# A change to a kernel

A Trainium2 kernel in raw Bass. Each change is traced through the code before it is run; then its result is given, and at the end why.

## The inputs

From the reference program:

~~~python
kernel_name = 'mk_recurrent_d1_jaxref_r4_6bab86'
~~~

The reference program's inputs, by name, type and shape:

~~~text
L0_attn_x: float32 [2, 2048, 256]
L0_attn_in_proj_w: float32 [1024, 256]
L0_attn_conv_w: float32 [512, 4]
L0_attn_conv_b: float32 [512]
L0_attn_x_proj_w: float32 [48, 512]
L0_attn_dt_proj_w: float32 [512, 16]
L0_attn_dt_proj_b: float32 [512]
L0_attn_A_log: float32 [512, 16]
L0_attn_D: float32 [512]
L0_attn_out_proj_w: float32 [256, 512]
L0_attn_mlp_w1: float32 [1024, 256]
L0_attn_mlp_w2: float32 [256, 1024]
L0_ffn_gate_w: float32 [256, 8]
L0_ffn_gate_b: float32 [8]
L0_ffn_w1: float32 [8, 256, 1024]
L0_ffn_b1: float32 [8, 1024]
L0_ffn_w2: float32 [8, 1024, 256]
L0_ffn_b2: float32 [8, 256]
~~~

## The kernel

This version passes the check below. Parts that the changes do not touch are left out, as marked.

~~~python
from contextlib import ExitStack
import concourse.bass as bass
from concourse import mybir
F32 = mybir.dt.float32
I32 = mybir.dt.int32
ALU = mybir.AluOpType
ACT = mybir.ActivationFunctionType
AX_X = mybir.AxisListType.X
P = 128
BATCH, SEQ, DM = 2, 2048, 256
DI = 2 * DM
NS = 16
RK = 16
XD = RK + 2 * NS
TAPS = 4
NE, HID = 8, 1024
BT = 512
NB = BATCH * SEQ // BT
NT = BT // P
AT = NB * NT
KC = DM // P
DC = DI // P
HC = HID // P
SLOTS = 256
TILES = (2 * BATCH * SEQ + NE * (SLOTS - 1)) // SLOTS
ZTILES = TILES + 1
# ... lines 27 to 34 left out
P_XPROJ = P_GATE + KC * NE
P_END = P_XPROJ + DC * XD
W1_COLS = KC * HID + HC
# ... lines 38 to 44 stand in the diff
           "DT0": 42, "DT1": 44, "DT2": 46, "DT3": 48, "SPE": 49, "SPL": 50, "DTA0": 51, "DTU0": 51,
           "DTA1": 54, "DTU1": 54}
STEPS_C = {"YE0": 38, "YE1": 38, "LOADN": 60, "Z0": 41, "Z1": 45,
# ... lines 48 to 66 stand in the diff
def events():
    out = [[] for _ in range(NK + 2 * BASE_STEP + 200)]
    for k in range(NK):
        out[k].append(("S", "STEP", k))
    for g in range(NB):
        out[1 + R_STEP * g] += [("R", "TX%d0" % g, None), ("R", "TX%d1" % g, None)]
        out[1 + R_STEP * g + R_STEP].append(("R", "LG%d" % g, None))
    for i in range(8):
        out[R_AT + i + (i > 3)].append(("R", "RO%d" % i, None))
# ... lines 76 to 83 stand in the diff
        for name, at in STEPS_A.items():
# ... lines 85 to 91 stand in the diff
    out[M_FROM].append(("M", "START", None))
    spent = 0
    for k in range(M_FROM, M_TO):
# ... lines 95 to 99 left out
    return [(k, *e) for k, slot in enumerate(out) for e in sorted(slot, key=lambda e: rank[e[0]])]
EVENTS = events()
def program(engine):
# ... lines 103 to 109 stand in the diff
        table[key] = (bank, count[bank])
        count[bank] += 1
    for kind, name, i in PROLOGUE + program("pe"):
# ... lines 113 to 119 stand in the diff
            take(key, 1 if name[3] == "0" else 3)
        elif key == ("R", "LG0", None):
            take(("R", "LG", None), 2)
        elif kind == "R" and name == "BL":
            take(key, 3)
        elif kind == "M" and name == "START":
# ... lines 126 to 131 stand in the diff
USES = bank_uses()
def mamba_moe(nc, x, params, weights, w_dt, moe1, moe2, moe_b2, gate_b, mlp, out, bc_rows, xn_rows, s_rows,
              slot_x, slot_y):
    with ExitStack() as ctx:
        def sb(name, shape, dtype=F32):
            return ctx.enter_context(nc.sbuf_tensor(name, shape, dtype))
        def sem(name):
            return ctx.enter_context(nc.semaphore(name))
# ... lines 140 to 142 left out
        w_out = wts[:, KC * 2 * DI:].rearrange("p (k n) -> p k n", k=DC)
        wdt = sb("wdt", [RK, DI])
        wm = sb("wm", [P, KC * HID + HC * DM])
# ... lines 146 to 164 stand in the diff
        xb = sb("xb", [P, NT, DM])
        xc = sb("xc", [P, 2, DC, BT])
        dt = sb("dt", [P, 2, DC, BT])
        dtu = sb("dtu", [P, 2, DC, BT])
        xdT = sb("xdT", [XD, BT])
        th = sb("th", [P, 2, BT])
        halo = sb("halo", [P, 2, DC, TAPS - 1])
        carry = sb("carry", [P, 2, NS * DC])
# ... lines 173 to 179 stand in the diff
        ms = sb("ms", [P, AT])
        cms = sb("cms", [P, NT])
        croot = sb("croot", [P, NT])
        eps = sb("eps", [P, 1])
        slots = sb("slots", [P, 2, AT], I32)
        gates = sb("gates", [P, 2, AT])
        eid = sb("eid", [P, ZTILES], I32)
        cmp, tie = wm[:, 0:AT * NE * NE], wm[:, AT * NE * NE:2 * AT * NE * NE]
        xs_flat = xs[:, :, :, :].rearrange("p b r d -> p (b r d)")
        ys_flat = ys[:, :, :, :].rearrange("p b r d -> p (b r d)")
        xsT_flat = xsT[:, :, :].rearrange("p k t -> p (k t)")
        xnT = (th, ys_flat.rearrange("p (k t) -> p k t", k=KC))
        AE = AT * NE
        lg, prob, rank, sel = (xs_flat[:, i * AE:(i + 1) * AE] for i in range(4))
# ... lines 194 to 202 left out
        ends = x1_flat[:, ENDS:ENDS + NE]
        base_ = x1_flat[:, BASE:BASE + NE]
        steps = x1_flat[:, STEPS:STEPS + 16]
# ... lines 206 to 215 stand in the diff
        params_in = sem("params_in")
        wm_in = sem("wm_in")
        consts = sem("consts")
        full_ = [sem("full%d" % i) for i in range(4)]
        free_ = [sem("free%d" % i) for i in range(4)]
        x_in = [sem("x_in%d" % g) for g in range(NB)]
# ... lines 222 to 227 left out
        zero_out = sem("zero_out")
        router = sem("router")
        router_exp = sem("router_exp")
        routed = sem("routed")
        scattered = sem("scattered")
        xa_in = sem("xa_in")
# ... lines 234 to 239 left out
        b_out = sem("b_out")
# ... lines 241 to 245 left out
        cb_in = [sem("cb_in%d" % i) for i in range(4)]
        decay_ready = sem("decay_ready")
        dbu_ready = sem("dbu_ready")
        scanned = sem("scanned")
        hc_ready = sem("hc_ready")
        carried = sem("carried")
        summed = sem("summed")
        y_acc = sem("y_acc")
        y_free = sem("y_free")
# ... lines 255 to 262 left out
        s_out = sem("s_out")
        w1_in = sem("w1_in")
        w2_in = sem("w2_in")
        xs_in = [sem("xs_in0"), sem("xs_in1")]
# ... lines 267 to 277 stand in the diff
        xn_t = xn_rows.rearrange("(m p t) d -> m p (t d)", p=P, t=NT)
        s_t = s_rows.rearrange("(m p t) d -> m p (t d)", p=P, t=NT)
        slot_x_t = slot_x.rearrange("(i p r) d -> i p (r d)", p=P, r=2)
# ... lines 281 to 285 left out
        def flat3(ap):
            return ap.rearrange("p t d -> p (t d)")
        def bank(key):
            return prod[:, USES[key][0], :]
        def full(eng, key):
            b, u = USES[key]
            eng.wait_ge(full_[b], u + 1)
        def free(eng, key):
            b, u = USES[key]
            if u:
                eng.wait_ge(free_[b], u)
        def read_out(eng, key):
            b, u = USES[key]
            eng.wait_ge(free_[b], u + 1)
        def is_full(key):
# ... lines 301 to 307 stand in the diff
            return xn_all[:, g * NT:(g + 1) * NT, :]
        def unit(v):
            return v // (2 * NS), v // NS % 2, v % NS
# ... lines 311 to 326 stand in the diff
                for norm in L_AFTER.get(name, ()):
                    do("L", norm, None)
            do("S", "FIRST", None)
# ... lines 330 to 333 left out
        def _(sp):
            sp.dma_start(x_dst(0), x_t[0, 0]).then_inc(x_in[0], 16)
# ... lines 336 to 339 left out
            for g in range(1, NB):
                sp.dma_start(x_dst(g), x_t[g // 2, g % 2]).then_inc(x_in[g], 16)
            def load_first(i):
                e = sp.value_load(eid[0:1, i:i + 1], min_val=0, max_val=NE - 1)
                sp.dma_start(w1[:, :], moe1[bass.ds(e, 1)].rearrange("a p n -> p (a n)")).then_inc(w1_in, 16)
            def load_second(i):
# ... lines 346 to 352 stand in the diff
                n, h, s = unit(v)
                if h == 0 and s == 0:
                    sp.wait_ge(b_out, n * 16 + 16)
                if v >= 4:
                    sp.wait_ge(dbu_ready, v - 3)
                sp.dma_start(bb[:, v % 4, :], bc_rows[n * 2 * NS + s, :].partition_broadcast(P)).then_inc(bb_in[v % 4], 16)
            def load_c(v):
                n, h, s = unit(v)
                if h == 0 and s == 0:
                    sp.wait_ge(b_out, n * 16 + 16)
                if v >= 4:
# ... lines 364 to 375 stand in the diff
                        load_c(i // 2 + 2)
                elif kind == "L" and name == "XN":
                    for g in range(NB):
                        sp.wait_ge(xn_ready, g * NT + NT)
                        sp.dma_start(xn_t[g], flat3(xn_all[:, g * NT:(g + 1) * NT, :])).then_inc(xn_out, 16)
                elif kind == "R" and name == "RO7":
                    sp.wait_ge(routed, 2)
                    sp.dma_start(wm[:, :], mlp).then_inc(wm_in, 16)
                elif kind == "A" and name == "LOADX" and i >= 1:
# ... lines 385 to 414 stand in the diff
                        load_first(0)
                        load_rows(0)
# ... lines 417 to 421 left out
                    elif name == "NEXT" and i < TILES - 1:
                        full(sp, ("M", "DN1", i))
                        load_second(i + 1)
# ... lines 425 to 431 stand in the diff
        @block.gpsimd
        def _(pool):
            def iota(dst, pattern, cm=0):
                nc.gpsimd.iota(dst, pattern, base=0, channel_multiplier=cm,
                               allow_small_or_imprecise_dtypes=True).then_inc(consts, 1)
            nc.gpsimd.memset(ident[:, :], 0.0).then_inc(consts, 1)
            nc.gpsimd.memset(below[:, :], 0.0).then_inc(consts, 1)
            nc.gpsimd.memset(earlier, 0.0).then_inc(consts, 1)
            nc.gpsimd.memset(seg, 1.0).then_inc(consts, 1)
# ... lines 441 to 443 left out
            nc.gpsimd.affine_select(out=below[:, :], in_=below[:, :], compare_op=ALU.is_ge, fill=1.0,
                                    base=0, pattern=[[-1, P]], channel_multiplier=1).then_inc(consts, 1)
            e3 = earlier.rearrange("p (e f) -> p e f", e=NE)
            nc.gpsimd.affine_select(out=e3, in_=e3, compare_op=ALU.is_ge, fill=1.0,
                                    base=0, pattern=[[-1, NE], [1, NE]], channel_multiplier=0).then_inc(consts, 1)
            nc.gpsimd.memset(seg.rearrange("p (e t) -> p e t", e=NE)[:, :, 0:1], 0.0).then_inc(consts, 1)
            nc.gpsimd.memset(ones[:, :], 1.0).then_inc(consts, 1)
            nc.gpsimd.memset(zeros, 0.0).then_inc(consts, 1)
            iota(steps, [[SLOTS, 16]])
# ... lines 453 to 464 stand in the diff
                        out=slot_x, out_offset=bass.IndirectOffsetOnAxis(ap=slots[:, k, j:j + 1], axis=0),
                        in_=xn_all[:, j, :], in_offset=None).then_inc(scattered, 16)
            def form(v):
                n, h, s = unit(v)
                if s == 0:
                    pool.wait_ge(dtu_ready, 2 * n + h + 1)
                pool.wait_ge(bb_in[v % 4], 16 * (v // 4) + 16)
                if v >= 3:
                    pool.wait_ge(scanned, 2 * (v - 3) + 2)
                b = bb[:, v % 4, :].rearrange("p (a t) -> p a t", a=1).broadcast_to([P, 2, BT])
# ... lines 475 to 489 stand in the diff
                    pool.wait_ge(ln_done, 2 * i + q + 1)
                    nc.gpsimd.tensor_tensor(dt[:, p, 2 * q:2 * q + 2, :], dt[:, p, 2 * q:2 * q + 2, :],
                                            dtu[:, p, 2 * q:2 * q + 2, :], ALU.add).then_inc(dt_ready, 1)
                elif kind == "A" and name[:3] == "DTU":
                    p, q = i % 2, int(name[3])
                    pool.wait_ge(dt_ready, 2 * i + q + 1)
                    read_out(pool, (kind, "IN2", i))
# ... lines 497 to 519 stand in the diff
        @block.scalar
        def _(act):
            act.wait_ge(stats, NORM_STEPS)
            nc.scalar.activation(roots[:, :, 0:NT], roots[:, :, 0:NT], ACT.Sqrt).then_inc(ln_root, 1)
# ... lines 524 to 526 left out
            nc.scalar.mul(neg_a, neg_a, -1.0).then_inc(neg_a_ready, 1)
# ... lines 528 to 541 left out
            def do(kind, name, i):
# ... lines 543 to 547 left out
                elif kind == "A":
                    p = i % 2
                    key = (kind, name, i)
                    if name == "XR":
                        if i == 0:
                            act.wait_ge(ln_root, 1)
                            act.wait_ge(xn_ready, NT)
                        else:
# ... lines 556 to 563 stand in the diff
                        if k == 0 and i >= 2:
                            full(act, ("C", "Z3", i - 2))
                        full(act, key)
                        nc.scalar.copy(xrT[:, p, k, :], bank(key)).then_inc(*is_free(key))
                    elif name == "HALO":
                        if i >= 1:
                            act.wait_ge(conv, i * DC * (TAPS - 1))
                        else:
                            act.wait_ge(consts, CONSTS)
# ... lines 573 to 624 left out
                elif kind == "C":
# ... lines 626 to 637 left out
                    elif name == "NORM":
                        act.wait_ge(c_inv, i + 1)
                        for t in range(NT):
                            last = nc.scalar.mul(xb[:, t, :], x1[:, t, :], croot[:, t:t + 1])
# ... lines 642 to 645 left out
                    elif name[:2] == "M1":
                        full(act, key)
                        nc.scalar.activation(th[:, USES[key][0], :], bank(key), ACT.Tanh, scale=0.5).then_inc(m_tanh, 1)
                elif kind == "L" and name == "ROOT":
                    act.wait_ge(stats, 2 * NORM_STEPS + 2 * (NB - 2))
                    nc.scalar.activation(roots[:, :, NT:], roots[:, :, NT:], ACT.Sqrt).then_inc(ln_root, 1)
                elif kind == "R" and name[:2] == "TX":
                    g, k = int(name[2]), int(name[3])
                    key = (kind, name, None)
                    full(act, key)
                    nc.scalar.copy(xnT[g % 2][:, k, :], bank(key)).then_inc(*is_free(key))
# ... lines 657 to 671 stand in the diff
                            key = ("M", "START", r)
                            full(act, key)
                            nc.scalar.copy(xsT[:, :, r:SLOTS:2], bank(key)[:, 0:KC * P].rearrange("p (k t) -> p k t", k=KC)
                                           ).then_inc(*is_free(key))
                        return
                    key = (kind, name, i)
                    if name[:2] == "UP":
                        pair = int(name[2])
                        full(act, key)
                        for j in range(2):
                            hc = 2 * pair + j
                            last = nc.scalar.activation(hid[:, 0, hc, :], bank(key)[:, j * SLOTS:(j + 1) * SLOTS],
# ... lines 684 to 703 left out
        def _(pe):
            pe.wait_ge(params_in, 64)
            pe.wait_ge(consts, CONSTS)
            def products(dst, lhs, rhs, n):
                for k in range(n):
                    last = pe.matmul(dst, lhs(k), rhs(k), start=(k == 0), stop=(k == n - 1))
                return last
            def transposes(dst, pieces):
                for j, src in enumerate(pieces):
                    last = pe.transpose(dst[:, j * P:j * P + P], src, ident[:, :])
                return last
            def do(kind, name, i):
                key = (kind, name, i)
                if kind == "A" and key in USES:
                    p = i % 2
                    dst = bank(key)
                    if name[:2] == "TR":
                        k = int(name[2])
# ... lines 722 to 728 stand in the diff
                            read_out(pe, (kind, "TR0", i))
                            read_out(pe, (kind, "TR1", i))
                        free(pe, key)
                        last = products(dst, lambda k: w_in[:, k, c * P:c * P + P], lambda k: xrT[:, p, k, :], KC)
                    elif name[:2] == "XD":
# ... lines 734 to 738 left out
                        last = products(dst[0:XD, 0:256], lambda c: par[:, P_XPROJ + c * XD:P_XPROJ + c * XD + XD],
                                        lambda c: xc[:, p, c, q * 256:q * 256 + 256], DC)
                    else:
                        c = int(name[2])
                        if c == 0:
                            read_out(pe, (kind, "XD0", i))
                            read_out(pe, (kind, "XD1", i))
# ... lines 746 to 765 stand in the diff
                    pe.wait_ge(xn_ready, g * NT + NT)
                    free(pe, key)
                    transposes(bank(key), [xn_all[:, g * NT + j, k * P:k * P + P] for j in range(NT)]).then_inc(*is_full(key))
                elif kind == "R" and name[:2] == "LG":
# ... lines 770 to 773 left out
                    for t in range(g * NT, g * NT + NT):
                        j = t - g * NT
                        last = products(bank(key)[:, t * NE:t * NE + NE], lambda k: xnT[g % 2][:, k, j * P:j * P + P],
# ... lines 777 to 831 left out
                elif kind == "M" and key in USES:
                    dst = bank(key)
                    if name[:2] == "UP":
# ... lines 835 to 843 left out
                        for r in range(2):
                            hc = 2 * pair + r
                            last = products(dst[:, r * SLOTS:(r + 1) * SLOTS], lambda k: w1v[:, k, hc * P:hc * P + P],
                                            lambda k: xsT[:, k, :], KC)
                    elif name == "MT":
                        pe.wait_ge(xs_in[(i + 1) % 2], 16 * ((i + 1) // 2) + 16)
                        free(pe, key)
                        last = transposes(dst, [xs[:, (i + 1) % 2, r, k * P:k * P + P] for k in range(KC) for r in range(2)])
                    else:
                        r = int(name[2])
# ... lines 854 to 864 stand in the diff
        def _(dve):
            count = [0]
# ... lines 867 to 870 left out
            def token_stats(g):
                dve.wait_ge(x_in[g], 16)
                for t in range(NT):
                    last = nc.vector.bn_stats(st[:, g * NT + t, :], xn_all[:, g * NT + t, :])
                norm_step(last)
                for t in range(NT):
                    last = nc.vector.bn_aggr(mv[:, g * NT + t, :], st[:, g * NT + t, :])
# ... lines 878 to 896 left out
            def step(ins):
                done[0] += 1
                ins.then_inc(router, 1)
                dve.wait_ge(router, done[0])
# ... lines 901 to 915 left out
            def route(piece):
# ... lines 917 to 967 left out
                elif piece == 7:
                    step(nc.vector.tensor_tensor(ecmp.rearrange("p (t e) -> p t e", e=NE), over_e(ti, ZTILES),
# ... lines 970 to 975 stand in the diff
            def do(kind, name, i):
                if kind == "L":
# ... lines 978 to 986 left out
                elif kind == "S" and name == "STEP":
# ... lines 988 to 990 left out
                    if s == 0 and c == 0 and h == 0 and n >= 2:
                        dve.wait_ge(carried, (n - 1) * BASE_STEP)
                    dve.wait_ge(decay_ready, k + 1)
                    dve.wait_ge(dbu_ready, v + 1)
# ... lines 995 to 1005 stand in the diff
                    if name[:2] == "CV":
                        c = int(name[2])
# ... lines 1008 to 1011 left out
                        for k in range(TAPS - 1):
# ... lines 1013 to 1015 left out
                            nc.vector.scalar_tensor_tensor(out=acc, in0=xpad[:, c, k:k + BT], scalar=w, in1=acc,
                                                           op0=ALU.mult, op1=ALU.add).then_inc(conv, 1)
                    elif name[:2] == "SL":
                        c = int(name[2])
# ... lines 1020 to 1025 stand in the diff
                elif kind == "C":
                    p = i % 2
# ... lines 1028 to 1034 stand in the diff
                    elif name[0] == "Z":
                        c = int(name[1])
                        dve.wait_ge(z_tanh, i * DC + c + 1)
                        nc.vector.scalar_tensor_tensor(out=bank(key), in0=th[:, USES[key][0], :], scalar=1.0,
                                                       in1=bank(key), op0=ALU.add, op1=ALU.mult).then_inc(z_silu, 1)
                        dve.wait_ge(z_silu, i * DC + c + 1)
                        dve.wait_ge(y_free, i * DC + c + 1)
# ... lines 1042 to 1054 left out
                    elif name[:2] == "M1":
                        q, pair = int(name[2]), int(name[3])
                        if q == 0 and pair == 0:
                            dve.wait_ge(scattered, 16 * 2 * AT)
                        dve.wait_ge(m_tanh, i * HC + q * (HC // 2) + pair + 1)
# ... lines 1060 to 1062 left out
                        ).then_inc(*is_free(key))
                    elif name[:2] == "M2":
                        q, r = int(name[2]), int(name[3])
                        full(dve, key)
# ... lines 1067 to 1086 stand in the diff
    from concourse.bass_utils import run_bass_kernel_spmd
    def a(name):
        return np.asarray(inputs[name])
    def rows(m):
# ... lines 1091 to 1112 left out
        return nc.dram_tensor(name, shape, F32, kind="Internal").ap()
# ... lines 1114 to 1118 left out
~~~

## The check

Each version is built for the chip and then run in the instruction-level simulator with its race detector on. The run must end, and the outputs must be finite and agree with the reference within bounds. A version can fail by a data race, a semaphore race, a deadlock, NaN or inf, wrong values, a read of memory that it has not written, or a refusal by the build. The simulator fills memory that was never written with NaN and refuses most reads of bytes that still belong to an earlier tile.

## Change 1, to the kernel above

~~~diff
--- before.py
+++ after.py
@@ -38,7 +38,8 @@
 NK = NB * NS * DC
 NV = NK // 2
 BASE_STEP = NS * DC
-ADDS = [n > 0 for n in range(NB)]
+GROUPS = [((1,) * NS,) * 2] + [((4,) * 4,) * 2] * (NB - 2) + [((4,) * 4, (2,) * 8)]
+HX = 6
 STEPS_A = {"LOADX": 0, "XR": 7, "TR0": 9, "TR1": 11, "HALO": 11, "IN0": 13, "CV0": 15, "TH0": 16, "SL0": 17,
            "IN1": 19, "CV1": 21, "TH1": 22, "SL1": 23, "IN2": 25, "CV2": 27, "TH2": 28, "SL2": 29,
            "IN3": 31, "CV3": 33, "TH3": 34, "SL3": 35, "HKEEP": 35, "XD0": 37, "XD1": 39, "BOUT": 40,
@@ -48,19 +49,50 @@
            "YE2": 70, "YE3": 70, "Z2": 71, "Z3": 74, "OUT0": 77, "OUT1": 79, "RMS": 81, "RCP": 82, "NORM": 82,
            "T10": 84, "T11": 86, "M100": 88, "M101": 90, "M102": 92, "M103": 94, "M200": 97, "M201": 99,
            "M110": 102, "M111": 104, "M112": 106, "M113": 108, "M210": 111, "M211": 113, "STORE": 115}
-L_AFTER = {"XR": ("L1", "L2"), "IN3": ("L3",), "CV0": ("L4",), "CV1": ("L5",), "CV2": ("L6",), "CV3": ("L7",),
-           "HKEEP": ("ROOT",), "DTU1": ("XN",)}
+L_AFTER = {"XR": ("L1", "L2", "L3", "L4"), "SL3": ("L5", "L6", "L7"), "HKEEP": ("ROOT",), "DTU1": ("XN",)}
+FIRST_A = ["LOADX", "XR", "TR0", "TR1", "HALO", "IN0", "IN1", "IN2", "IN3", "CV0", "TH0", "CV1", "TH1", "SL0", "CV2", "TH2",
+           "SL1", "CV3", "TH3", "SL2", "SL3", "HKEEP", "XD0", "XD1", "BOUT", "DT0", "DT1", "DT2", "DT3", "SPE", "SPL",
+           "DTA0", "DTU0", "DTA1", "DTU1"]
 R_STEP, R_AT = 1, 10
 M_WORK = ["UP0", "UP1", "UP2", "UP3", "MT", "DN0", "DN1", "NEXT"]
-M_FROM, M_TO = 56, NK
-D_FROM, D_STEP = NK + 12, 6
+M_FROM, M_TO = 52, NK - 38
+D_STEPS = [{"GA": M_TO + 2 + 8 * g, "MX": M_TO + 11 + 8 * g} for g in range(5)] + [
+    {"GA": NK + 2, "MX": NK + 16}, {"GA": NK + 10, "MX": NK + 36}, {"GA": NK + 16, "MX": NK + 48, "FI": NK + 52}]
 COST = {"UP": 4, "MT": 1, "DN": 9, "TR": 1, "IN": 4, "XD": 4, "DT": 2, "Z": 4, "OU": 8, "T1": 1,
         "M1": 4, "M2": 8}
 LATER = {"act": {"R": 1, "M": 1, "C": 1, "A": 1}, "dve": {"M": 1, "C": 1, "A": 0}, "pool": {"Y": 1, "A": 1},
          "pe": {"Y": 4}, "sp": {"M": 2}}
+def y_units():
+    units, q = [], 0
+    for n in range(NB):
+        for sizes in GROUPS[n]:
+            for size in sizes:
+                units += [(q, j, size) for j in range(size)]
+                q += 1
+    return units
+Y_UNIT = y_units()
+Y_GROUPS = Y_UNIT[-1][0] + 1
+LAST_UNIT = {q: v for v, (q, j, size) in enumerate(Y_UNIT)}
+FIRST_UNIT = {q: v for v, (q, j, size) in enumerate(Y_UNIT) if j == 0}
+def adds_before(v):
+    return sum(1 for u in range(v) if Y_UNIT[u][1])
+def y_buffers():
+    free, table, back = [(-1, i, None) for i in range(HX)], [], []
+    for v, (q, j, size) in enumerate(Y_UNIT):
+        free += [e for e in back if e[0] <= 2 * v + 99]
+        back = []
+        free.sort(key=lambda e: e[0])
+        at, buf, what = free.pop(0)
+        table.append((buf, what))
+        if j:
+            back.append((2 * v + 4, buf, ("summed", adds_before(v) + 1)))
+        if j == size - 1:
+            back.append((2 * v + 6, table[FIRST_UNIT[q]][0], ("y_acc", q + 1)))
+    return table
+HX_OF = y_buffers()
 def cost(kind, name):
     if kind == "Y":
-        return 4
+        return 4 if name == "ACC" else 0
     if kind not in "MAC" or name[:3] in ("DTA", "DTU"):
         return 0
     return COST.get(name[:2], COST.get(name[:1], 0))
@@ -76,8 +108,11 @@
     out[R_AT + 4].append(("R", "BL", None))
     for t in range(AT):
         out[R_AT + 9 + t].append(("R", "SC%d" % t, None))
-    for w in range(NV // 2):
-        out[4 * w + 3].append(("Y", "SUM", w))
+    for v in range(NV):
+        if Y_UNIT[v][1]:
+            out[2 * v + 1].append(("Y", "ADD", v))
+        if Y_UNIT[v][1] == Y_UNIT[v][2] - 1:
+            out[2 * v + 1].append(("Y", "ACC", Y_UNIT[v][0]))
     for n in range(NB):
         for name, at in STEPS_C.items():
             out[n * BASE_STEP + at].append(("C", name, n))
@@ -85,7 +120,12 @@
             if n + 1 < NB:
                 out[n * BASE_STEP + at].append(("A", name, n + 1))
     for g in range(NB):
-        out[D_FROM + D_STEP * g if g < NB - 1 else NK + BASE_STEP].append(("D", None, g))
+        at = D_STEPS[g]
+        out[at["GA"]] += [("D", "LD", g), ("D", "GA", g), ("D", "GT", g)]
+        out[at["MX"]] += [("D", "MX0", g), ("D", "MX1", g)]
+        fi = at.get("FI", at["MX"] + 1)
+        out[fi] += [("D", "FI0", g), ("D", "FI1", g)]
+        out[fi + 1].append(("D", "ST", g))
     work = [(w, t) for t in range(TILES) for w in M_WORK]
     other = [sum(cost(kind, name) for kind, name, i in slot) for slot in out]
     total = sum(cost("M", w) for w, t in work) + sum(other[M_FROM:M_TO])
@@ -103,7 +143,7 @@
     later = LATER.get(engine, {})
     return [e for k, q, e in sorted((k + later.get(kind, 0), q, (kind, name, i))
                                     for q, (k, kind, name, i) in enumerate(EVENTS))]
-PROLOGUE = [("A", name, 0) for name in STEPS_A]
+PROLOGUE = [("A", name, 0) for name in FIRST_A]
 def bank_uses():
     count, table, toggle = [0] * 4, {}, 0
     def take(key, bank):
@@ -113,7 +153,7 @@
         key = (kind, name, i)
         first = kind == "A" and i == 0
         if kind == "A" and name[:2] in ("TR", "IN", "XD", "DT") and name[:3] not in ("DTA", "DTU"):
-            take(key, int(name[2]) % 2 if first else 0)
+            take(key, int(name[2]) if first else 0)
         elif kind == "C" and name[:2] in ("Z0", "Z1", "Z2", "Z3", "OU", "T1", "M1", "M2"):
             take(key, int(name[-1]) % 2 if i == NB - 1 and name not in ("Z0", "Z1") else 1)
         elif kind == "R" and name[:2] == "TX":
@@ -126,6 +166,9 @@
             take(("M", "START", 0), 2)
             take(("M", "START", 1), 3)
         elif kind == "M" and name != "NEXT" and key != ("M", "MT", TILES - 1):
+            take(key, 2 + toggle)
+            toggle = 1 - toggle
+        elif kind == "D" and name in ("GT", "MX0", "MX1"):
             take(key, 2 + toggle)
             toggle = 1 - toggle
     return table
@@ -146,19 +189,17 @@
         wm1 = wm[:, 0:KC * HID].rearrange("p (k n) -> p k n", k=KC)
         wm2 = wm[:, KC * HID:].rearrange("p (k n) -> p k n", k=HC)
         ident = sb("ident", [P, P])
-        ones = sb("ones", [P, P])
-        below = sb("below", [P, P])
+        gmat = sb("gmat", [P, AT * NE])
+        ones, below = gmat[:, 0:P], gmat[:, P:2 * P]
         late = sb("late", [P, 2 * HC * SLOTS + W1_COLS + HC * DM])
         hid = late[:, 0:2 * HC * SLOTS].rearrange("p (b k t) -> p b k t", b=2, k=HC)
         w1 = late[:, 2 * HC * SLOTS:2 * HC * SLOTS + W1_COLS]
         w2 = late[:, 2 * HC * SLOTS + W1_COLS:].rearrange("p (k n) -> p k n", k=HC)
         xn_all = late[:, 0:AT * DM].rearrange("p (t d) -> p t d", t=AT)
         w1v = w1[:, 0:KC * HID].rearrange("p (k n) -> p k n", k=KC)
-        b2pad = sb("b2pad", [P, DM])
         xs = sb("xs", [P, 2, 2, DM])
         xsT = sb("xsT", [P, KC, SLOTS])
         ys = sb("ys", [P, 2, 2, DM])
-        xa = sb("xa", [P, NT, DM])
         x1 = sb("x1", [P, NT, DM])
         xrT = sb("xrT", [P, 2, KC, BT])
         xpad = sb("xpad", [P, DC, TAPS - 1 + BT])
@@ -173,7 +214,7 @@
         bb = sb("bb", [P, 4, BT])
         cb = sb("cb", [P, 4, BT])
         dbu = sb("dbu", [P, 3, 2, BT])
-        hxc = sb("hxc", [P, 4, 2, BT])
+        hxc = sb("hxc", [P, HX, 2, BT])
         st = sb("st", [P, AT, 6])
         mv = sb("mv", [P, AT, 2])
         roots = sb("roots", [P, 2, AT])
@@ -206,10 +247,15 @@
         ti = x1_flat[:, TI:TI + ZTILES]
         ef = x1_flat[:, EF:EF + ZTILES]
         ecmp = x1_flat[:, 384:384 + ZTILES * NE]
-        zeros = xb[:, :, :].rearrange("p t d -> p (t d)")
+        zeros = xc[:, 1, 0:2, :].rearrange("p c t -> p (c t)")
         ZROWS = NT * P
-        gy = dt[:, :, :, :].rearrange("p b c t -> p (b c t)").rearrange("p (b k t d) -> p b k t d", b=2, k=2, t=NT)
-        sx = dtu[:, :, :, :].rearrange("p b c t -> p (b c t)").rearrange("p (b k t d) -> p b k t d", b=2, k=2, t=NT)
+        gy = [w.rearrange("p (k t d) -> p k t d", k=2, t=NT) for w in
+              (w1[:, 0:KC * HID], late[:, 2 * HC * SLOTS + W1_COLS:])]
+        sx = [w.rearrange("p (k t d) -> p k t d", k=2, t=NT) for w in
+              (late[:, 0:HC * SLOTS], dtu[:, 0, :, :].rearrange("p c t -> p (c t)"))]
+        diag = [w.rearrange("p (k t m) -> p k t m", k=2, t=NT) for w in (xs_flat, ys_flat)]
+        gate_t = xdT[0:NE, :]
+        b2 = xsT[0:NE, 0, :]
         state = ctx.enter_context(nc.psum_tensor("state", [P, 2, BT], F32))
         ysum = ctx.enter_context(nc.psum_tensor("ysum", [P, 2, BT], F32))
         prod = ctx.enter_context(nc.psum_tensor("prod", [P, 4, BT], F32))
@@ -267,11 +313,10 @@
         ys_out = [sem("ys_out0"), sem("ys_out1")]
         gathered = [sem("gathered0"), sem("gathered1")]
         sx_in = [sem("sx_in0"), sem("sx_in1")]
-        d_scaled = sem("d_scaled")
-        d_mixed = sem("d_mixed")
+        b2_in = sem("b2_in")
+        d_diag = sem("d_diag")
         d_gate = sem("d_gate")
         d_prod = sem("d_prod")
-        d_ready = sem("d_ready")
         stored = [sem("stored0"), sem("stored1")]
         x_t = x.rearrange("(b h t p) d -> h b p t d", b=BATCH, t=NT, p=P)
         out_t = out.rearrange("(b h t p) d -> h b p t d", b=BATCH, t=NT, p=P)
@@ -301,7 +346,7 @@
             return full_[USES[key][0]], 1
         def is_free(key):
             return free_[USES[key][0]], 1
-        CONSTS = 16
+        CONSTS = 15
         NORM_STEPS = 7
         neg_a = par[:, P_ALOG:P_ALOG + NS * DC]
         def x_dst(g):
@@ -311,16 +356,6 @@
         def col(k):
             n, h, s = unit(k // 2)
             return s * DC + 2 * h + k % 2
-        def store(sp, g):
-            sp.wait_ge(d_ready, g + 1)
-            sp.dma_start(out_t[g // 2, g % 2], sx[:, g % 2, 0]).then_inc(stored[g % 2], 16)
-        def finish(dve, g):
-            b = g % 2
-            dve.wait_ge(d_gate, g + 1)
-            dve.wait_ge(sx_in[b], 32 * (g // 2 + 1))
-            nc.vector.tensor_tensor(sx[:, b, 0], sx[:, b, 0], gy[:, b, 0], ALU.mult).then_inc(d_prod, 1)
-            dve.wait_ge(d_prod, g + 1)
-            nc.vector.tensor_tensor(sx[:, b, 0], sx[:, b, 0], sx[:, b, 1], ALU.add).then_inc(d_ready, 1)
         def walk(engine, do):
             for kind, name, i in PROLOGUE:
                 do(kind, name, i)
@@ -346,7 +381,6 @@
                 e = sp.value_load(eid[0:1, i:i + 1], min_val=0, max_val=NE - 1)
                 sp.dma_start(w2[:, :, :].rearrange("p k n -> p (k n)"),
                              moe2[bass.ds(e, 1)].rearrange("a p n -> p (a n)")).then_inc(w2_in, 16)
-                sp.dma_start(b2pad[0:1, :], moe_b2[bass.ds(e, 1)]).then_inc(w2_in, 16)
             def load_rows(i):
                 sp.dma_start(xs[:, i % 2, :, :].rearrange("p r d -> p (r d)"), slot_x_t[i]).then_inc(xs_in[i % 2], 16)
             def load_b(v):
@@ -364,12 +398,13 @@
                     sp.wait_ge(hc_ready, 2 * (v - 3))
                 sp.dma_start(cb[:, v % 4, :], bc_rows[n * 2 * NS + NS + s, :].partition_broadcast(P)).then_inc(cb_in[v % 4], 16)
             def do(kind, name, i):
-                if kind == "S" and name == "FIRST":
+                key = (kind, name, i)
+                if key == ("A", "BOUT", 0):
                     for v in range(3):
                         load_b(v)
                     for v in range(2):
                         load_c(v)
-                elif kind == "S" and i % 2 == 0:
+                elif kind == "S" and name == "STEP" and i % 2 == 0:
                     if i // 2 + 3 < NV:
                         load_b(i // 2 + 3)
                     if i // 2 + 2 < NV:
@@ -385,30 +420,36 @@
                     if i == 1:
                         sp.wait_ge(xn_out, 16 * NB)
                     full(sp, ("A", "TR1", i - 1))
-                    sp.dma_start(flat3(xa[:, :, :]), xn_t[i]).then_inc(xa_in, 16)
+                    if i >= 3:
+                        full(sp, ("C", "T11", i - 3))
+                    sp.dma_start(flat3(xb[:, :, :]), xn_t[i]).then_inc(xa_in, 16)
                 elif kind == "C" and name == "LOADN":
                     if i == 0:
                         sp.wait_ge(routed, 2)
                     else:
                         sp.wait_ge(s_out, i * 16)
                     sp.dma_start(flat3(x1[:, :, :]), xn_t[i]).then_inc(x1_in, 16)
-                elif kind == "C" and name == "STORE":
+                elif kind == "C" and name == "STORE" and i < NB - 1:
                     read_out(sp, ("C", "M210", i))
                     read_out(sp, ("C", "M211", i))
                     sp.dma_start(s_t[i], flat3(x1[:, :, :])).then_inc(s_out, 16)
-                elif kind == "D":
-                    g = i
-                    if g == 0:
-                        sp.wait_ge(scanned, NK)
-                        sp.wait_ge(s_out, 16 * (NB - 1))
-                    if g == NB - 1:
-                        sp.wait_ge(s_out, 16 * NB)
-                    if g >= 2:
-                        sp.wait_ge(stored[g % 2], 16 * (g // 2))
-                    sp.dma_start(flat3(sx[:, g % 2, 0]), s_t[g]).then_inc(sx_in[g % 2], 16)
-                    sp.dma_start(sx[:, g % 2, 1], x_t[g // 2, g % 2]).then_inc(sx_in[g % 2], 16)
-                    if g >= 1:
-                        store(sp, g - 1)
+                elif kind == "D" and name == "LD":
+                    if i == 0:
+                        for b in range(2):
+                            sp.wait_ge(ys_out[b], 16 * ((TILES + 1 - b) // 2))
+                        sp.dma_start(b2, moe_b2).then_inc(b2_in, 16)
+                    if i == 1:
+                        sp.wait_ge(dbu_ready, (NB - 1) * 2 * NS)
+                    if i >= 2:
+                        sp.wait_ge(stored[i % 2], 16 * (i // 2))
+                    sp.dma_start(sx[i % 2][:, 1], x_t[i // 2, i % 2]).then_inc(sx_in[i % 2], 16)
+                    if i < NB - 1:
+                        sp.wait_ge(s_out, 16 * (i + 1))
+                        sp.dma_start(flat3(sx[i % 2][:, 0]), s_t[i]).then_inc(sx_in[i % 2], 16)
+                elif kind == "D" and name == "ST":
+                    read_out(sp, (kind, "MX0", i))
+                    read_out(sp, (kind, "MX1", i))
+                    sp.dma_start(out_t[i // 2, i % 2], sx[i % 2][:, 0]).then_inc(stored[i % 2], 16)
                 elif kind == "M":
                     if name == "START":
                         sp.wait_ge(scattered, 16 * 2 * AT)
@@ -425,7 +466,6 @@
                         if i < TILES - 2:
                             load_rows(i + 2)
             walk("sp", do)
-            store(sp, NB - 1)
             for b in range(2):
                 sp.wait_ge(stored[b], 16 * NB // 2)
                 sp.wait_ge(ys_out[b], 16 * ((TILES + 1 - b) // 2))
@@ -453,12 +493,8 @@
             iota(ti, [[1, ZTILES]])
             nc.gpsimd.memset(halo[:, :, :, :], 0.0).then_inc(consts, 1)
             nc.gpsimd.memset(carry[:, :, :], 0.0).then_inc(consts, 1)
-            nc.gpsimd.memset(b2pad[:, :], 0.0).then_inc(consts, 1)
             nc.gpsimd.memset(eps[:, :], RMS_EPS).then_inc(consts, 1)
             pool.wait_ge(consts, CONSTS)
-            for i in range(ZTILES * SLOTS // ZROWS):
-                pool.dma_start(slot_x[i * ZROWS:(i + 1) * ZROWS, :].rearrange("(p t) d -> p (t d)", p=P),
-                               zeros).then_inc(zero_out, 16)
             def scatter(j):
                 for k in range(2):
                     pool.indirect_dma_start(
@@ -475,15 +511,19 @@
                 nc.gpsimd.tensor_tensor(dbu[:, v % 3, :, :], dtu[:, n % 2, 2 * h:2 * h + 2, :], b,
                                         ALU.mult).then_inc(dbu_ready, 1)
             def do(kind, name, i):
-                if kind == "S" and name == "FIRST":
-                    form(0)
-                    form(1)
-                elif kind == "S" and i % 2 == 0 and i // 2 + 2 < NV:
+                if kind == "S" and name == "STEP" and i % 2 == 0 and i // 2 + 2 < NV:
                     form(i // 2 + 2)
-                elif kind == "Y" and ADDS[i // NS]:
-                    pool.wait_ge(hc_ready, 4 * i + 4)
-                    a = 2 * (i % 2)
-                    nc.gpsimd.tensor_tensor(hxc[:, a, :, :], hxc[:, a, :, :], hxc[:, a + 1, :, :],
+                elif kind == "A" and name == "HKEEP" and i == 0:
+                    pool.wait_ge(x_in[NB - 1], 16)
+                    for z in range(ZTILES * SLOTS // ZROWS):
+                        pool.dma_start(slot_x[z * ZROWS:(z + 1) * ZROWS, :].rearrange("(p t) d -> p (t d)", p=P),
+                                       zeros).then_inc(zero_out, 16)
+                elif kind == "Y" and name == "ADD":
+                    to, piece = HX_OF[FIRST_UNIT[Y_UNIT[i][0]]][0], HX_OF[i][0]
+                    pool.wait_ge(hc_ready, 2 * i + 2)
+                    if Y_UNIT[i][1] > 1:
+                        pool.wait_ge(summed, adds_before(i))
+                    nc.gpsimd.tensor_tensor(hxc[:, to, :, :], hxc[:, to, :, :], hxc[:, piece, :, :],
                                             ALU.add).then_inc(summed, 1)
                 elif kind == "A" and name[:3] == "DTA":
                     p, q = i % 2, int(name[3])
@@ -497,23 +537,25 @@
                     read_out(pool, (kind, "IN3", i))
                     nc.gpsimd.tensor_tensor(dtu[:, p, 2 * q:2 * q + 2, :], dt[:, p, 2 * q:2 * q + 2, :],
                                             xc[:, p, 2 * q:2 * q + 2, :], ALU.mult).then_inc(dtu_ready, 1)
+                    if i == 0 and q == 0:
+                        form(0)
+                        form(1)
                 elif kind == "R" and name[:2] == "SC":
                     if name == "SC0":
                         pool.wait_ge(routed, 2)
                         pool.wait_ge(zero_out, 16 * (ZTILES * SLOTS // ZROWS))
                     scatter(int(name[2:]))
-                elif kind == "D":
+                elif kind == "D" and name == "GA":
                     g = i
                     if g == 0:
-                        pool.wait_ge(scanned, NK)
                         for b in range(2):
                             pool.wait_ge(ys_out[b], 16 * ((TILES + 1 - b) // 2))
                     if g >= 2:
-                        pool.wait_ge(d_prod, g - 1)
+                        full(pool, (kind, "MX1", g - 2))
                     for t in range(NT):
                         for k in range(2):
                             pool.indirect_dma_start(
-                                out=gy[:, g % 2, k, t, :], out_offset=None, in_=slot_y,
+                                out=gy[g % 2][:, k, t, :], out_offset=None, in_=slot_y,
                                 in_offset=bass.IndirectOffsetOnAxis(ap=slots[:, k, g * NT + t:g * NT + t + 1], axis=0)
                             ).then_inc(gathered[g % 2], 16)
             walk("pool", do)
@@ -556,8 +598,8 @@
                             act.wait_ge(ln_root, 2)
                             act.wait_ge(xa_in, i * 16)
                         for t in range(NT):
-                            rows = xn_all[:, t, :] if i == 0 else xa[:, t, :]
-                            last = nc.scalar.mul(xa[:, t, :], rows, roots[:, 1, i * NT + t:i * NT + t + 1])
+                            rows = xn_all[:, t, :] if i == 0 else xb[:, t, :]
+                            last = nc.scalar.mul(xb[:, t, :], rows, roots[:, 1, i * NT + t:i * NT + t + 1])
                         last.then_inc(xr_ready, 1)
                     elif name[:2] == "TR":
                         k = int(name[2])
@@ -657,15 +699,30 @@
                 elif kind == "R" and name == "RO0":
                     act.wait_ge(router, 3)
                     nc.scalar.activation(lg, lg, ACT.Exp).then_inc(router_exp, 1)
-                elif kind == "D":
+                elif kind == "D" and name == "GA":
                     g = i
-                    act.wait_ge(gathered[g % 2], 16 * 2 * NT * (g // 2 + 1))
-                    for t in range(NT):
-                        j = g * NT + t
-                        last = nc.scalar.mul(gy[:, g % 2, 0, t, :], gy[:, g % 2, 0, t, :], gates[:, 0, j:j + 1])
-                    last.then_inc(d_scaled, 1)
-                    act.wait_ge(d_mixed, g + 1)
-                    nc.scalar.activation(gy[:, g % 2, 0], gy[:, g % 2, 0], ACT.Silu).then_inc(d_gate, 1)
+                    if g == 0:
+                        for b in range(2):
+                            act.wait_ge(ys_out[b], 16 * ((TILES + 1 - b) // 2))
+                    if g >= 2:
+                        full(act, (kind, "MX1", g - 2))
+                    for k in range(2):
+                        for t in range(NT):
+                            j = g * NT + t
+                            last = nc.scalar.mul(diag[g % 2][:, k, t, :], ident[:, :], gates[:, k, j:j + 1])
+                    last.then_inc(d_diag, 1)
+                elif kind == "D" and name == "GT":
+                    key = (kind, name, i)
+                    if i == 0:
+                        act.wait_ge(b_out, 16 * NB)
+                    else:
+                        full(act, (kind, "MX1", i - 1))
+                    full(act, key)
+                    nc.scalar.copy(gate_t, bank(key)[0:NE, :]).then_inc(*is_free(key))
+                elif kind == "D" and name[:2] == "MX":
+                    key = (kind, name, i)
+                    full(act, key)
+                    nc.scalar.activation(bank(key), bank(key), ACT.Silu).then_inc(d_gate, 1)
                 elif kind == "M":
                     if name == "START":
                         for r in range(2):
@@ -722,7 +779,7 @@
                         if k == 0:
                             pe.wait_ge(xr_ready, i + 1)
                         free(pe, key)
-                        last = transposes(dst, [xa[:, j, k * P:k * P + P] for j in range(NT)])
+                        last = transposes(dst, [xb[:, j, k * P:k * P + P] for j in range(NT)])
                     elif name[:2] == "IN":
                         c = int(name[2])
                         if c == 0:
@@ -746,20 +803,18 @@
                         free(pe, key)
                         last = pe.matmul(dst, wdt[:, c * P:c * P + P], xdT[0:RK, :], start=True, stop=True)
                     last.then_inc(*is_full(key))
-                elif kind == "Y":
-                    n, h, pair = i // NS, i // 8 % 2, i % 8
-                    if pair == 0 and i:
-                        pe.wait_ge(y_free, 2 * (2 * n + h))
-                    if ADDS[n]:
-                        pe.wait_ge(summed, sum(ADDS[:n]) * NS + i % NS + 1)
-                        pieces = [2 * (i % 2)]
+                elif kind == "Y" and name == "ACC":
+                    v = LAST_UNIT[i]
+                    first = FIRST_UNIT[i] % NS == 0
+                    if first and v >= NS:
+                        pe.wait_ge(y_free, 2 * (v // NS))
+                    if Y_UNIT[v][1]:
+                        pe.wait_ge(summed, adds_before(v) + 1)
                     else:
-                        pe.wait_ge(hc_ready, 4 * i + 4)
-                        pieces = [2 * (i % 2), 2 * (i % 2) + 1]
+                        pe.wait_ge(hc_ready, 2 * v + 2)
                     for c in range(2):
-                        for a in pieces:
-                            last = pe.matmul(ysum[:, c, :], ident[:, :], hxc[:, a, c, :], start=(pair == 0 and a == pieces[0]),
-                                             stop=(pair == 7 and a == pieces[-1]))
+                        last = pe.matmul(ysum[:, c, :], ident[:, :], hxc[:, HX_OF[FIRST_UNIT[i]][0], c, :], start=first,
+                                         stop=v % NS == NS - 1)
                     last.then_inc(y_acc, 1)
                 elif kind == "R" and name[:2] == "TX":
                     g, k = int(name[2]), int(name[3])
@@ -854,11 +909,33 @@
                         if r == 0:
                             read_out(pe, ("M", "UP2", i))
                             read_out(pe, ("M", "UP3", i))
-                            pe.wait_ge(w2_in, i * 32 + 32)
+                            pe.wait_ge(w2_in, i * 16 + 16)
                         free(pe, key)
-                        for k in range(HC):
-                            pe.matmul(dst[:, 0:DM], hid[:, 0, k, r:SLOTS:2], w2[:, k, :], start=(k == 0), stop=False)
-                        last = pe.matmul(dst[:, 0:DM], ones[:, :], b2pad[:, :], start=False, stop=True)
+                        last = products(dst[:, 0:DM], lambda k: hid[:, 0, k, r:SLOTS:2], lambda k: w2[:, k, :], HC)
+                    last.then_inc(*is_full(key))
+                elif kind == "D" and name == "GT":
+                    if i == 0:
+                        pe.wait_ge(routed, 2)
+                    free(pe, key)
+                    for t in range(NT):
+                        j = i * NT + t
+                        last = pe.matmul(bank(key)[0:NE, t * P:t * P + P], gmat[:, j * NE:j * NE + NE], ident[:, :],
+                                         start=True, stop=True)
+                    last.then_inc(*is_full(key))
+                elif kind == "D" and name[:2] == "MX":
+                    b = i % 2
+                    if name == "MX0":
+                        pe.wait_ge(gathered[b], 16 * 2 * NT * (i // 2 + 1))
+                        pe.wait_ge(d_diag, i + 1)
+                        pe.wait_ge(b2_in, 16)
+                        read_out(pe, (kind, "GT", i))
+                    free(pe, key)
+                    for r in range(2):
+                        t = 2 * int(name[2]) + r
+                        dst = bank(key)[:, r * DM:r * DM + DM]
+                        for k in range(2):
+                            pe.matmul(dst, diag[b][:, k, t, :], gy[b][:, k, t, :], start=(k == 0), stop=False)
+                        last = pe.matmul(dst, gate_t[:, t * P:t * P + P], b2, start=False, stop=True)
                     last.then_inc(*is_full(key))
             walk("pe", do)
         @block.vector
@@ -970,6 +1047,7 @@
                                                  over_t(ends, ZTILES), ALU.is_ge))
                     step(nc.vector.tensor_reduce(ef, ecmp.rearrange("p (t e) -> p t e", e=NE), AX_X, ALU.add))
                     step(nc.vector.tensor_scalar(ef, ef, float(NE - 1), None, ALU.min))
+                    step(nc.vector.tensor_tensor(gmat[:, :], sel, prob, ALU.mult))
                     nc.vector.tensor_copy(eid[:, :], ef).then_inc(routed, 1)
                     dve.wait_ge(routed, 1)
                     dve.sem_inc(routed, 1)
@@ -995,11 +1073,15 @@
                     nc.vector.tensor_tensor_scan(state[:, c, :], state[:, c, :], dbu[:, v % 3, c, :],
                                                  carry[:, n % 2, col(k):col(k) + 1], ALU.mult, ALU.add
                                                  ).then_inc(scanned, 1)
-                    dve.wait_ge(cb_in[v % 4], 16 * (v // 4) + 16)
-                    if v >= 4:
-                        dve.wait_ge(y_acc, v // 2 - 1)
+                    buf, what = HX_OF[v]
+                    if c == 0:
+                        dve.wait_ge(cb_in[v % 4], 16 * (v // 4) + 16)
+                        if what and what[0] == "summed":
+                            dve.wait_ge(summed, what[1])
+                        elif what:
+                            dve.wait_ge(y_acc, what[1])
                     dve.wait_ge(scanned, k + 1)
-                    nc.vector.tensor_tensor(hxc[:, v % 4, c, :], state[:, c, :], cb[:, v % 4, :],
+                    nc.vector.tensor_tensor(hxc[:, buf, c, :], state[:, c, :], cb[:, v % 4, :],
                                             ALU.mult).then_inc(hc_ready, 1)
                 elif kind == "A":
                     p = i % 2
@@ -1020,6 +1102,8 @@
                         key = (kind, "IN%d" % c, i)
                         if c == 0 and i >= 2:
                             full(dve, ("C", "OUT1", i - 2))
+                        if c == 0 and i == 1:
+                            dve.wait_ge(zero_out, 16 * (ZTILES * SLOTS // ZROWS))
                         dve.wait_ge(tanh_c, i * DC + c + 1)
                         nc.vector.scalar_tensor_tensor(out=xc[:, p, c, :], in0=dtu[:, p, c, :], scalar=1.0,
                                                        in1=bank(key), op0=ALU.add, op1=ALU.mult).then_inc(*is_free(key))
@@ -1028,7 +1112,7 @@
                     key = (kind, name, i)
                     if name[:2] == "YE":
                         c = int(name[2])
-                        dve.wait_ge(y_acc, 8 * (2 * i + c // 2) + 8)
+                        dve.wait_ge(y_acc, Y_UNIT[(2 * i + c // 2) * NS + NS - 1][0] + 1)
                         nc.vector.scalar_tensor_tensor(out=xc[:, p, c, :], in0=xc[:, p, c, :],
                                                        scalar=par[:, P_D + c:P_D + c + 1], in1=ysum[:, c % 2, :],
                                                        op0=ALU.mult, op1=ALU.add).then_inc(y_free, 1)
@@ -1067,20 +1151,22 @@
                         nc.vector.scalar_tensor_tensor(out=x1[:, 2 * q + r, :], in0=bank(key)[:, 0:DM], scalar=0.5,
                                                        in1=x1[:, 2 * q + r, :], op0=ALU.mult, op1=ALU.add
                                                        ).then_inc(*is_free(key))
-                elif kind == "D":
-                    g = i
-                    b = g % 2
-                    dve.wait_ge(d_scaled, g + 1)
-                    for t in range(NT):
-                        j = g * NT + t
-                        last = nc.vector.scalar_tensor_tensor(out=gy[:, b, 0, t, :], in0=gy[:, b, 1, t, :],
-                                                              scalar=gates[:, 1, j:j + 1], in1=gy[:, b, 0, t, :],
-                                                              op0=ALU.mult, op1=ALU.add)
-                    last.then_inc(d_mixed, 1)
-                    if g >= 1:
-                        finish(dve, g - 1)
+                elif kind == "D" and name[:2] == "FI":
+                    b, q = i % 2, int(name[2])
+                    key = (kind, "MX%d" % q, i)
+                    pieces = bank(key).rearrange("p (t d) -> p t d", t=2)
+                    last = i == NB - 1
+                    s_rows_ = x1[:, 2 * q:2 * q + 2, :] if last else sx[b][:, 0, 2 * q:2 * q + 2, :]
+                    dve.wait_ge(d_gate, 2 * i + q + 1)
+                    if q == 0:
+                        dve.wait_ge(sx_in[b], 16 * (2 * (i // 2 + 1) - last))
+                    if last:
+                        read_out(dve, ("C", "M2%d1" % q, i))
+                    nc.vector.tensor_tensor(pieces, pieces, s_rows_, ALU.mult).then_inc(d_prod, 1)
+                    dve.wait_ge(d_prod, 2 * i + q + 1)
+                    nc.vector.tensor_tensor(sx[b][:, 0, 2 * q:2 * q + 2, :], pieces, sx[b][:, 1, 2 * q:2 * q + 2, :],
+                                            ALU.add).then_inc(*is_free(key))
             walk("dve", do)
-            finish(dve, NB - 1)
 def kernel(**inputs):
     import numpy as np
     import concourse.bacc as bacc
~~~

### Trace

1. Hunks in order.
- Schedule constants: `GROUPS`, `HX = 6`, new `L_AFTER`, `FIRST_A`, `M_FROM, M_TO = 52, NK - 38`, `D_STEPS`; then `Y_UNIT`, `HX_OF`.
- `events()`: Y becomes ADD/ACC; D becomes LD, GA, GT, MX0, MX1, FI0, FI1, ST.
- `bank_uses()`: block 0 takes `int(name[2])`; D GT/MX0/MX1 take `2 + toggle`.
- Buffers: `gmat` covers `ones`/`below`; `b2pad` and `xa` go (`xb` serves); `hxc` has 6 slots; `zeros` moves to `xc[:, 1, 0:2, :]`; `gy`, `sx`, `diag`, `gate_t`, `b2` become views.
- Semaphores `b2_in`, `d_diag` come; `d_scaled`, `d_mixed`, `d_ready` go; `CONSTS` is 15.
- SP: early b/c loads, LOADX into `xb`, LD and ST. Pool: late zero DMA, ADD, gathers. ACT: diagonals, gate copy, Silu. PE: ACC, GT, MX, no DN bias matmul. DVE: `gmat`, `hxc` waits, FI.

2. Numbers: NB=8, NT=4, AT=32, NK=512, NV=256, BASE_STEP=64, TILES=39, ZTILES=40, M_TO=474. `CONSTS` drops by one with the `b2pad` memset, so 15 agrees.

3. Space. Growth is `hxc` 2*2*512 = 2048 columns, less `b2pad` 256 and `xa` 1024: +768 columns, or 3072 bytes. The tensors other than `par` come to roughly 52,800 columns against about 53,200 (about 208 KiB), leaving some 400 for `par`, whose full width is in lines left out. `P_XPROJ`'s 192, `P_ALOG`'s 64 and the gate's 16 fit. The total cannot be closed exactly; nothing printed exceeds it.

4. Is `zeros` overwritten while being read? Pool memsets it before `pool.wait_ge(consts, CONSTS)` and issues 20 DMAs at HKEEP of block 0, reaching 320 on `zero_out`. The first write to `xc[:, 1]` is SL0 of block 1, behind `dve.wait_ge(zero_out, 16 * (ZTILES * SLOTS // ZROWS))` = 320. Closed.

5. Can `xb` serve both LOADX/XR and NORM? LOADX(i) stands at 64(i-1) and waits `full` of TR1(i-1), and of T11(i-3) for i>=3. NORM(i-2) stands at 64(i-2)+82 = 64(i-1)+18. On ACT it follows the TR1(i) copy at 64(i-1)+11, and that copy waits `full(act, key)`, so PE has finished reading. LOADX(i+1) at 64i waits T11(i-2). PE matmuls complete in program order by the Trainium skill's TensorE page, so T10 is covered. Closed.

6. `hxc` slots. Block 0 has size 1: v pops the slot of v-6 and waits `y_acc` for that group. ACC of v-6 stands on PE at 2(v-6)+5, against DVE step 2v. Block 1: v=32 pops release time 58, v=33 pops 60, v=34 pops 62, v=35 pops 64, v=36 pops 66, v=37 pops 68. v=38 takes the slot of piece 33 and waits for its `summed`. v=41 takes the first slot of group 32..35 and waits its ACC, placed at 75 against step 82. ADD(u) on pool stands at 2u+2 and needs only `hc_ready` 2u+2. It precedes form(u+3), which needs `scanned` 2u+2. No cycle, and six slots never run out. The ACC starts only on `FIRST_UNIT[i] % NS == 0`, and each c has its own 2 KiB bank. Closed.

7. Early b/c loads: SP's branch for `("A", "BOUT", 0)` comes first in `do`. Does it hide SP's own BOUT? The printed SP branches contain no other BOUT, so the DMA raising `b_out` is issued in lines left out on another engine. `form(0)` and `form(1)` follow DTU0 and need `dtu_ready` 1 only. Closed on printed lines.

8. `gmat` replaces `ones`/`below` in piece 7. BL's product is consumed earlier in routing, and the DN matmul that read `ones` is removed. GT on PE waits `routed` 2, after the `gmat` step. The contents of `sel` and `prob` at that point are set by lines left out.

9. D views: `gy[0]` is `w1`, `sx[0]` is hid's first buffer, and `diag` is `xs`/`ys`. The gathers, LD(0) and the diagonal writes wait on both `ys_out` totals, 16*20 and 16*19, which follow the last DN. Closed for g=0.

10. D banks. Places: GA list of g=0 at 474+2 = 476; g=1 at 474+2+8 = 484; MX of g=0 at 474+11 = 485. GT is added in the GA slot. D has no entry in `LATER` for PE or ACT, so both engines meet GT(0), GT(1), then MX0(0), MX1(0). M work is laid over `range(M_FROM, M_TO)`, which stops before 474. R events end by about 50, and C of the last block takes banks 0 and 1. Nothing else flips `toggle` between 484 and 485, so with t the value at GT(0):
- GT(0): bank 2+t
- GT(1): bank 3-t
- MX0(0): bank 2+t
- MX1(0): bank 3-t
MX1(0) is therefore the next use of GT(1)'s bank. Call GT(1)'s use number u and MX1(0)'s u+1.

11. Who frees GT(1)'s bank? Only ACT's copy, `nc.scalar.copy(gate_t, bank(key)[0:NE, :]).then_inc(*is_free(key))`. Before it, for i=1, ACT executes `full(act, (kind, "MX1", i - 1))`, that is MX1(0), to protect the single `gate_t`. This waits `full_[3-t] >= u+2`. PE's GT(1) raises it only to u+1; the last unit comes from MX1(0).

12. What does MX1(0) need on PE? It executes `free(pe, key)`, a wait for `free_[3-t] >= u+1`. Uses before GT(1) supply u; the missing one is the copy of step 11. ACT waits for MX1(0) to be full, while PE waits for the GT(1) copy that ACT has not reached. Could another engine raise either count? GT has a branch only on PE and ACT, and MX1's free increment comes from DVE only after MX1 is full. The loop is closed.

13. Does a hidden M placement alter it? A leftover M event at 474 would shift t, but GT(1) and MX1(0) stay two takes apart with only MX0(0) between, so their banks still agree. The cycle does not depend on t or on timing. Engine queues do not help, since the waits stand in ACT's and PE's own streams.

14. Remaining places. FI's `tensor_tensor` has one PSUM input and one SBUF input, and writes fp32 to PSUM, so it is legal. Silu writes PSUM in fp32 from ACT. MX accumulates two 256-column groups per bank one after another, so a `start` clearing bits of a finished group does no harm. GT's four `start=True` products accumulate nothing further.

15. Weighing. The ACT/PE cycle over GT(1) and MX1(0) is met on every schedule, near step 484. The earlier new accesses (`xb`, `hxc`, `zeros`) close. Lines left out on space and gate contents leave a small remainder. Forecast: the kernel stops in the D phase, PE waiting for a free bank and ACT for MX1 of block 0.

Verdict before the run: it deadlocks (chance of passing: 4 in 100).

### Result

The version deadlocked.

~~~text
DeadlockException: Deadlock detected!
simulate(): machine quiescent with 41 timeline(s) still parked — deadlock:
  Core 0: PE waits for ACT, ACT waits for PE.
  Core 0: PE is stuck at I-11520 (Matmult, kernel.py:937): free3 (Sem110) is 148 and must be >= 149. AC
~~~

## Trying a fix

Steps 10 to 12 found it: PE at `free3` 148, needing 149, is `MX1(0)` awaiting `GT(1)`'s copy; the ACT line is cut. Moving every `GT` beside its `MX` orders all blocks. SP's `LD(7)` at 528 likewise precedes needed `ST(5)` at 530, so it moves to 532.

~~~diff
--- before.py
+++ after.py
@@ -58,5 +58,5 @@
 M_FROM, M_TO = 52, NK - 38
 D_STEPS = [{"GA": M_TO + 2 + 8 * g, "MX": M_TO + 11 + 8 * g} for g in range(5)] + [
-    {"GA": NK + 2, "MX": NK + 16}, {"GA": NK + 10, "MX": NK + 36}, {"GA": NK + 16, "MX": NK + 48, "FI": NK + 52}]
+    {"GA": NK + 2, "MX": NK + 16}, {"GA": NK + 10, "MX": NK + 36}, {"GA": NK + 20, "MX": NK + 48, "FI": NK + 52}]
 COST = {"UP": 4, "MT": 1, "DN": 9, "TR": 1, "IN": 4, "XD": 4, "DT": 2, "Z": 4, "OU": 8, "T1": 1,
         "M1": 4, "M2": 8}
@@ -122,6 +122,6 @@
     for g in range(NB):
         at = D_STEPS[g]
-        out[at["GA"]] += [("D", "LD", g), ("D", "GA", g), ("D", "GT", g)]
-        out[at["MX"]] += [("D", "MX0", g), ("D", "MX1", g)]
+        out[at["GA"]] += [("D", "LD", g), ("D", "GA", g)]
+        out[at["MX"]] += [("D", "GT", g), ("D", "MX0", g), ("D", "MX1", g)]
         fi = at.get("FI", at["MX"] + 1)
         out[fi] += [("D", "FI0", g), ("D", "FI1", g)]
~~~

`GT(g)` now follows `MX1(g-1)` on PE and ACT, and its bank is freed by `FI0(g-1)`, which stands earlier. `LD(7)` follows `ST(5)`; the other loads already follow their stores. No hand-written count or space changes. The gate values from `sel` and `prob`, and races or wrong values in the D phase that the deadlock hid, remain the risk. The ordering itself closes for all eight blocks. Chance of passing: 80 in 100.

The patched version passed the check.

The run confirms both moves together; neither was run alone, so the code alone supports the `LD(7)` half, and the patched version was not run on a chip. The patch cures the fault. It gives up placing `GT(g)` at the earlier `GA` place, so the ACT copy no longer has those steps before `MX0(g)`. It also moves `GA(7)`, with its gathers and diagonals, to 532, though only the load needed a later place.

## Why change 1 failed

The rule is that a wait must not stand, in its own engine's stream, before the increment that it needs or before a release that its producer needs, directly or through other engines. `full(act, (kind, "MX1", i - 1))` is right as a guard on the single `gate_t`, but it demands that MX1(g-1) be reachable on PE before the GT(g) copy, and the event order broke that. Before the change the D phase took no bank of `prod` and had no PE work, so neither wait existed.

The same rule holds for SP: LD(7) waits for `stored[1]` to reach 48, and the last 16 come from ST(5), issued later by SP itself. No run showed this stop by itself.

The code decides this. A chip would hang too: the waits stand in each engine's own program, and the Trainium skill's hang page lists unsatisfiable semaphore waits as a cause.

The trace in hindsight. Steps 10 to 12 decided it, and they hold. Two steps say "only" and leave out a wait: in step 6 ADD(u) needs not only `hc_ready`, since with `Y_UNIT[i][1] > 1` it also waits on `summed`, and in step 7 `form(0)` and `form(1)` also wait on `bb_in`. The adds behind `summed` stand earlier on the same engine and the loads behind `bb_in` are issued at BOUT(0), so neither omission changes the outcome.

The trace missed the LD(7)/ST(5) wait on SP; step 9 closed only g=0. It lies behind the first deadlock, and the patched version does not have it. Step 3's space total, step 7's `b_out` source and step 8's `sel` and `prob` contents rested on left-out lines; the patched version passed the whole check with all three unchanged, so none of them was an obstacle.

To carry over. When events of a software pipeline are moved or split, list for each engine the order of the new events, and check that no wait depends, directly or through a chain of other engines' waits, on something that comes later on the waiting engine. Do this for the regular trips, such as g=1 here, and for every trip where the step constants change, such as g=7.
